# A change to a kernel

A Trainium2 kernel in raw Bass. Each change is traced through the code before it is run; then its result is given, and at the end why.

## The inputs

From the reference program:

~~~python
kernel_name = 'mk_prb_d1_jaxref_r8_612c96'
~~~

The reference program's inputs, by name, type and shape:

~~~text
L0_attn_x: float32 [16, 512, 128]
L0_attn_W_B: float32 [128, 128]
L0_attn_b_B: float32 [128]
L0_attn_W_C: float32 [128, 128]
L0_attn_b_C: float32 [128]
L0_attn_W_dt1: float32 [128, 32]
L0_attn_b_dt1: float32 [32]
L0_attn_W_dt2: float32 [32, 128]
L0_attn_b_dt2: float32 [128]
L0_attn_omega_base: float32 [128]
L0_attn_D: float32 [128]
L0_attn_W_out: float32 [128, 128]
L0_attn_b_out: float32 [128]
L0_ffn_W1: float32 [8, 128, 512]
L0_ffn_b1: float32 [8, 512]
L0_ffn_W2: float32 [8, 512, 128]
L0_ffn_b2: float32 [8, 128]
L0_ffn_Wg: float32 [128, 8]
L0_ffn_bg: float32 [8]
~~~

## The kernel

This version passes the check below. Parts that the changes do not touch are left out, as marked.

~~~python
from contextlib import ExitStack
import concourse.bass as bass
from concourse import mybir
ALU = mybir.AluOpType
ACT = mybir.ActivationFunctionType
F32 = mybir.dt.float32
F16 = mybir.dt.float16
BF16 = mybir.dt.bfloat16
I32 = mybir.dt.int32
U32 = mybir.dt.uint32
AX = mybir.AxisListType.X
RMAX = bass.bass_isa.ReduceOp.max
P = 128
B, SEQ, D = 16, 512, 128
TOK = B * SEQ
TPB = SEQ // P
T = B * TPB
E, FF, K = 8, 512, 2
CH = FF // P
RANK = 32
TILE = 512
GROUPS = TILE // P
N_TILES = K * TOK // TILE + E - 1
ROWS = N_TILES * TILE
ROW = D + 1
NOWHERE = 65535
ROUND = 1.5 * 2.0 ** 23
TWO_PI = 6.283185
U = 4
def need(eng, sem, count):
    if isinstance(count, int) and count <= 0:
        return
    eng.wait_ge(sem, count)
def steps(eng, n, body, unroll=U, peel=1, between=None, done=0):
    for j in range(done, peel * unroll):
        body(j // unroll, j % unroll)
    if between:
        between()
    with eng.Fori(peel, n // unroll) as k:
        for q in range(unroll):
            body(k, q)
    for j in range(n // unroll * unroll, n):
        body(j // unroll, j % unroll)
def program(nc, x, W_B, b_B, W_C, b_C, W_dt1, b_dt1, W_dt2, b_dt2, omega, D_skip, W_out, b_out,
            W1, b1, W2, b2, Wg, bg, out):
    with ExitStack() as ctx:
        def sb(name, shape, dt=F32):
            return ctx.enter_context(nc.sbuf_tensor(name, shape, dt))
        def sem(name):
            return ctx.enter_context(nc.semaphore(name))
        grouped = nc.dram_tensor("grouped", (ROWS, ROW), F32, kind="Internal").ap()
        expert_out = nc.dram_tensor("expert_out", (K * TOK, D), F32, kind="Internal").ap()
# ... lines 53 to 55 left out
        ps = ctx.enter_context(nc.psum_tensor("ps", [P, 8, 512], F32))
        acc = sb("acc", [P, T, D])
        row = sb("row", [P, T, ROW])
# ... lines 59 to 64 left out
        ident = sb("ident", [P, P])
        before = sb("before", [P, P], BF16)
# ... lines 67 to 70 left out
        wG = sb("wG", [P, E])
        wdt1 = sb("wdt1", [P, RANK])
        wdt1T = sb("wdt1T", [RANK, P])
        wdt2 = sb("wdt2", [RANK, P])
        wdt = sb("wdt", [P, P])
        cols = sb("cols", [P, 8])
        bout = sb("bout", [P, D])
        skip = sb("skip", [P, D])
        bgate = sb("bgate", [P, E])
        b1rows = sb("b1rows", [E * CH, P])
        b1T = sb("b1T", [P, E * CH])
        b2diag = sb("b2diag", [P, TPB, D])
        pT = sb("pT", [P, U, P])
        pTs = sb("pTs", [P, P])
# ... lines 85 to 100 left out
        lg = sb("lg", [P, T, E])
        pr = sb("pr", [P, T, E])
        gw = sb("gw", [P, T, E])
        g1 = sb("g1", [P, T, E])
        g2 = sb("g2", [P, T, E])
        stats = g2[:].rearrange("p t e -> p (t e)")[:, 0:T * 6].rearrange("p (t c) -> p t c", c=6)
        mask16 = sb("mask16", [P, T, E], BF16)
        mx = sb("mx", [P, T])
        sm = sb("sm", [P, T])
        m12 = sb("m12", [P, K, T])
        gk = sb("gk", [P, K, T])
        den = sb("den", [P, T])
        den0 = sb("den0", [P, T])
# ... lines 114 to 117 left out
        skipped = [v[:].rearrange("p t e -> p (t e)").rearrange("p (j d) -> p j d", j=TPB) for v in (lg, pr, gw, g1)]
# ... lines 119 to 125 left out
        def flat(v):
            return v[:].rearrange("p a b -> p (a b)")
# ... lines 128 to 137 left out
        def cut(v, at, n, dt=F32):
            words = n * (2 if dt == F16 else 4) // 4
            w = v[:, at[0]:at[0] + words]
            at[0] += words
            return w.bitcast(dt) if dt != F32 else w
        spent, at, at_spent = row[:].rearrange("p t c -> p (t c)"), [0], [0]
# ... lines 144 to 156 left out
        consts_in, w_in, b2_in, pads_out = sem("consts_in"), sem("w_in"), sem("b2_in"), sem("pads_out")
        pool_const, dve_const = sem("pool_const"), sem("dve_const")
        pe_setup, dve_setup, act_setup = sem("pe_setup"), sem("dve_setup"), sem("act_setup")
        passed = sem("passed")
        stats_done, moment, var_done, rstd_done, xn_done = (sem(n) for n in (
            "stats_done", "moment", "var_done", "rstd_done", "xn_done"))
        turned, xnT2_done, xnT_done, logits_done = (sem(n) for n in (
            "turned", "xnT2_done", "xnT_done", "logits_done"))
        row_done, skip_done, bout_done, bias_done = (sem(n) for n in (
            "row_done", "skip_done", "bout_done", "bias_done"))
        gate, gate_max, gate_exp, gate_mask, ranked, p_ready, p_turned, pT_done, pos_ready, tile_ready = (
            sem(n) for n in ("gate", "gate_max", "gate_exp", "gate_mask", "ranked", "p_ready", "p_turned",
                             "pT_done", "pos_ready", "tile_ready"))
        dest_done, scattered = sem("dest_done"), [sem("scattered0"), sem("scattered1")]
        topsq_done = sem("topsq_done")
        sumsq_done, maxsq_done, scales_done, scale_step, b1max_done = (sem(n) for n in (
# ... lines 173 to 188 left out
        N_CONSTS = 15
        LOADS = 4
        SPL = B // LOADS
        @block.sync
        def _(sp):
            def load_x(i):
                sp.dma_start(acc[:, i * SPL * TPB:(i + 1) * SPL * TPB, :].rearrange("p (b j) d -> p b j d", j=TPB),
                             x_seq[:, i * SPL:(i + 1) * SPL]).then_inc(x_in[i], 16)
# ... lines 197 to 208 left out
            sp.dma_start(grouped.rearrange("(p r) c -> p r c", p=P),
                         padrow[:, None, :].to_broadcast([P, ROWS // P, ROW])).then_inc(pads_out, 16)
            sp.wait_ge(scattered[0], 16 * T)
            sp.wait_ge(scattered[1], 16 * T)
            sp.wait_ge(pads_out, 16)
            def load(k, q):
                j = k * U + q
                need(sp, goes_done, j - U + 1)
                need(sp, xt_done, j - U + 1)
                sp.dma_start(xs[q], grouped[bass.ds(j * TILE, TILE), :].rearrange("(h p) c -> p h c", p=P)
                             ).then_inc(xs_in[q], 16)
# ... lines 220 to 228 left out
                             ).then_inc(back_in[b % (B // 2)], 16)
        @block.gpsimd
        def _(pool):
            nc.gpsimd.memset(ident[:], 0.0)
            nc.gpsimd.memset(ones16[:], 1.0)
            nc.gpsimd.memset(zeros[:], 0.0)
            nc.gpsimd.memset(minus_half[:], -0.5)
            nc.gpsimd.memset(padrow[:], 0.0)
            nc.gpsimd.iota(desc[:], pattern=[[-1, E]], base=E, channel_multiplier=0,
                           allow_small_or_imprecise_dtypes=True)
            nc.gpsimd.iota(jrow[:], pattern=[[1, N_TILES]], base=0, channel_multiplier=0,
                           allow_small_or_imprecise_dtypes=True)
            nc.gpsimd.memset(b2diag[:], 0.0).then_inc(pool_const, 1)
            pool.wait_ge(pool_const, 1)
            nc.gpsimd.affine_select(out=ident[:], in_=ident[:], compare_op=ALU.not_equal, fill=1.0, base=0,
                                    pattern=[[-1, P]], channel_multiplier=1)
            nc.gpsimd.affine_select(out=before[:], in_=ones16[:], compare_op=ALU.is_gt, fill=0.0, base=0,
                                    pattern=[[1, P]], channel_multiplier=-1)
            nc.gpsimd.iota(padrow[:, D:ROW].bitcast(I32), pattern=[[0, 1]], base=NOWHERE,
                           channel_multiplier=0).then_inc(pool_const, 1)
            pool.wait_ge(pool_const, 2)
            def first(k, q):
                t = bass.ds(k * U * TPB, U * TPB)
                pool.wait_ge(var_done, k + 1)
                nc.gpsimd.tensor_tensor(rstd[:, t], vare[:, t], minus_half[:], ALU.pow).then_inc(rstd_done, 1)
            def add_bias(k, q):
                b = k * U + q
                ts = bass.ds(b * TPB, TPB)
                pool.wait_ge(xn_done, TPB * (b + 1))
                pool.sem_inc(passed, 1)
                nc.gpsimd.tensor_tensor(acc[:, ts, :], acc[:, ts, :], bout[:, None, :].to_broadcast([P, TPB, D]),
                                        ALU.add).then_inc(bout_done, 1)
                pool.wait_ge(bout_done, b + 1)
                pool.wait_ge(skip_done, b + 1)
                pool.sem_inc(passed, 1)
                nc.gpsimd.tensor_tensor(acc[:, ts, :], acc[:, ts, :], skipped[q], ALU.add).then_inc(bias_done, 1)
            first(0, 0)
            first(1, 0)
            pool.wait_ge(consts_in, 16 * N_CONSTS)
            add_bias(0, 0)
            add_bias(0, 1)
            first(2, 0)
            add_bias(0, 2)
            add_bias(0, 3)
            first(3, 0)
            steps(pool, B, add_bias, done=U)
            pool.wait_ge(topsq_done, 1)
            nc.gpsimd.partition_all_reduce(maxsq[:], topsq[:], P, RMAX).then_inc(maxsq_done, 1)
            pool.wait_ge(b1max_done, 1)
            nc.gpsimd.partition_all_reduce(b1max[:], b1m[:], P, RMAX).then_inc(maxsq_done, 1)
            for w, (hi, lo) in enumerate(((w1h, w1l), (w2h, w2l))):
                pool.wait_ge(w_high, w + 1)
                nc.gpsimd.tensor_tensor(lo[:], wst[:, w, :], hi[:], ALU.subtract).then_inc(w_low, 1)
            for c in range(K):
                if c:
                    pool.wait_ge(scattered[0], 16 * T)
                nc.gpsimd.iota(row[:, :, D].bitcast(I32).rearrange("p (b j) -> p b j", j=TPB),
                               pattern=[[SEQ, B], [1, TPB]], base=c * TOK, channel_multiplier=TPB
                               ).then_inc(dest_done, 1)
                pool.wait_ge(dest_done, c + 1)
                if c == 0:
                    pool.wait_ge(pads_out, 16)
                    pool.wait_ge(pos_ready, 1)
                for t in range(T):
                    nc.gpsimd.indirect_dma_start(
                        grouped, bass.IndirectOffsetOnAxis(ap=pos[:, c, t:t + 1].bitcast(U32), axis=0),
                        row[:, t, :], None,
                        bounds_check=ROWS - 1, oob_is_err=False).then_inc(scattered[c], 16)
            def scatter(k, q):
                j, u = k * U + q, q % 2
                pool.wait_ge(y_done, j + 1)
                pool.wait_ge(goes_done, j + 1)
                pool.sem_inc(passed, 1)
                for h in range(GROUPS):
                    nc.gpsimd.indirect_dma_start(
                        expert_out, bass.IndirectOffsetOnAxis(ap=goes[:, q, h:h + 1].bitcast(U32), axis=0),
                        ysb[u][:, h, :], None, bounds_check=K * TOK - 1, oob_is_err=False).then_inc(y_out[u], 16)
            steps(pool, N_TILES, scatter)
        @block.tensor
        def _(pe):
            pe.wait_ge(consts_in, 16 * N_CONSTS)
            pe.wait_ge(pool_const, 2)
            nc.tensor.transpose(ps[0:RANK, 0, 0:P], wdt1[:], ident[:])
            nc.tensor.transpose(ps[:, 1, 0:E * CH], b1rows[:], ident[0:E * CH, 0:E * CH]).then_inc(pe_setup, 1)
            pe.wait_ge(act_setup, 1)
            nc.tensor.matmul(ps[:, 2, 0:P], wdt1T[:], wdt2[:], start=True, stop=True)
            nc.tensor.matmul(ps[:, 3, 0:1], wdt2[:], cols[0:RANK, 2:3], start=True, stop=True).then_inc(pe_setup, 1)
            pe.wait_ge(act_setup, 4)
            def logits(k, q):
                b, u = k * U + q, q % 2
                pe.wait_ge(xnT2_done, b + 1)
                for j in range(TPB):
                    mm = nc.tensor.matmul(ps[:, 2, bass.ds((b * TPB + j) * E, E)], xnT2[:, u, j:SEQ:TPB], wG[:],
                                          start=True, stop=True, skip_group_check=True)
                mm.then_inc(logits_done, 1)
            def turn(k, q):
                b, u = k * U + q, q % 2
                need(pe, xnT_done, b - 1)
                pe.wait_ge(xn_done, TPB * (b + 1))
                for j in range(TPB):
                    mm = nc.tensor.transpose(ps[:, u, j * P:(j + 1) * P], xn2[:, u, j, :], ident[:])
                mm.then_inc(turned, 1)
                if isinstance(k, int) and k == 0 and q == 0:
                    return
                logits(*((k, q - 1) if q else (k - 1, U - 1)))
            steps(pe, B, turn)
            logits(B // U - 1, U - 1)
            pe.wait_ge(gate_mask, 1)
            nc.tensor.matmul(ps[:, 3, :], before[:], mask16[:].rearrange("p t e -> p (t e)"), start=True, stop=True)
            nc.tensor.matmul(ps[:, 4, :], ones16[:], mask16[:].rearrange("p t e -> p (t e)"), start=True, stop=True
                             ).then_inc(ranked, 1)
            pe.wait_ge(p_ready, 1)
            for g in range(U):
                mm = nc.tensor.transpose(ps[:, 5, g * P:(g + 1) * P],
                                         gw[:, g * 16:(g + 1) * 16, :].rearrange("p t e -> p (t e)"), ident[:])
            mm.then_inc(p_turned, 1)
            def z(k, q):
                b, u = k * U + q, q % 2
                need(pe, relz_done, b - 1)
                need(pe, absz_done, b - 1)
                nc.tensor.matmul(ps[:, u, :], wdt[:], xnT[:, bass.ds(b, 1), :].rearrange("p a s -> p (a s)"),
                                 start=True, stop=True).then_inc(z_done, 1)
            pe.wait_ge(xnT_done, B)
            steps(pe, B, z)
            pe.wait_ge(b2_in, 16 * (T // U))
            pe.wait_ge(bias_done, B)
            pe.wait_ge(pos_ready, 1)
            def project(k, q):
                b, u = k * U + q, q % 2
                need(pe, acc_done, b - 1)
                if q == 0:
                    pe.wait_ge(pTs_done, k + 1)
                bank = ps[:, 6 + u, :]
                rows = slice(q * TPB * E, (q + 1) * TPB * E)
                nc.tensor.matmul(bank, pTs[rows, :], b2diag[rows].rearrange("p j d -> p (j d)"),
                                 start=True, stop=False, skip_group_check=True)
                nc.tensor.matmul(bank, ident[:], acc[:, bass.ds(b * TPB, TPB), :].rearrange("p j d -> p (j d)"),
                                 start=False, stop=False, skip_group_check=True)
                pe.wait_ge(ret_done, b + 1)
                for j in range(TPB):
                    mm = nc.tensor.matmul(ps[:, 6 + u, j * D:(j + 1) * D], ret[:, u, j:SEQ:TPB], wO[:],
                                          start=False, stop=(j == TPB - 1), skip_group_check=True)
                mm.then_inc(out_done, 1)
            def write_read(k, q):
                b, u = k * U + q, q % 2
                need(pe, content_done, b - 1)
                need(pe, ret_done, b - 1)
                xb = xnT[:, bass.ds(b, 1), :].rearrange("p a s -> p (a s)")
                nc.tensor.matmul(ps[:, 2 + u, :], wB[:], xb, start=True, stop=True)
                nc.tensor.matmul(ps[:, 4 + u, :], wC[:], xb, start=True, stop=True).then_inc(bc_done, 1)
                if isinstance(k, int) and k == 0 and q == 0:
                    return
                project(*((k, q - 1) if q else (k - 1, U - 1)))
            steps(pe, B, write_read)
            def turn_tile(k, q):
                j, u = k * U + q, q % 2
                pe.wait_ge(xs_in[q], 16 * (k + 1))
                for h in range(GROUPS):
                    mm = nc.tensor.transpose(ps[:, u, h * P:(h + 1) * P], xs[q][:, h, 0:D], ident[:])
                mm.then_inc(xt_done, 1)
            def weights_of(k, q):
                return pe.value_load(tile_column[0:1, bass.ds(k * U + q, 1)], min_val=0, max_val=(E - 1) * FF)
            def layer1(k, q, w0):
                j, u = k * U + q, q % 2
                pe.wait_ge(xl_done, j + 1)
                need(pe, gelu_done, CH * j)
                for c in range(CH):
                    o = ps[:, 2 + c, :]
                    hi, lo = (w[:, bass.ds(w0 + c * P, P)] for w in (w1h, w1l))
                    nc.tensor.matmul(o, hi, xh[q], start=True, stop=False)
                    nc.tensor.matmul(o, hi, xl[q], start=False, stop=False)
                    nc.tensor.matmul(o, lo, xh[q], start=False, stop=True).then_inc(l1_done, 1)
            def layer2(k, q, w0):
                j, u = k * U + q, q % 2
                pe.wait_ge(hl_done, CH * (j + 1))
                for h in range(GROUPS):
                    o = ps[:, 6 + u, h * D:(h + 1) * D]
                    for c in range(CH):
                        hi, lo = (w[:, bass.ds(w0 + c * D, D)] for w in (w2h, w2l))
                        a, b = (v[u][:, c, h * P:(h + 1) * P] for v in (hh, hl))
                        nc.tensor.matmul(o, a, hi, start=(c == 0), stop=False, skip_group_check=True)
                        nc.tensor.matmul(o, a, lo, start=False, stop=False, skip_group_check=True)
                        mm = nc.tensor.matmul(o, b, hi, start=False, stop=(c == CH - 1), skip_group_check=True)
                mm.then_inc(l2_done, 1)
            column = [None, None]
            def tile_step(k, q):
# ... lines 415 to 420 left out
                next_column = None if last else weights_of(k, q + 1)
                if not (isinstance(k, int) and k * U + q + 2 >= N_TILES):
                    turn_tile(*((k, q + 2) if q + 2 < U else (k + 1, q + 2 - U)))
                if not (isinstance(k, int) and k == 0 and q == 0):
                    layer2(*((k, q - 1) if q else (k - 1, U - 1)), column[0])
                column[:] = column[1], next_column
            turn_tile(0, 0)
            turn_tile(0, 1)
            project(B // U - 1, U - 1)
            pe.wait_ge(w_low, 2)
            pe.wait_ge(w_high, 2)
            pe.wait_ge(tile_ready, 1)
            steps(pe, N_TILES, tile_step)
            layer2((N_TILES - 1) // U, (N_TILES - 1) % U, column[0])
        @block.scalar
        def _(act):
            def col(i, v, n=P):
                act.dma_start(cols[0:n, i:i + 1], v.rearrange("(a b) -> a b", b=1)).then_inc(consts_in, 16)
            for i, v, n in ((0, b_B, P), (1, b_C, P), (2, b_dt1, RANK), (3, b_dt2, P), (4, omega, P)):
                col(i, v, n)
            for dst, src in ((wB, W_B), (wC, W_C), (wO, W_out), (wG, Wg), (wdt1, W_dt1), (wdt2, W_dt2)):
                act.dma_start(dst[:], src).then_inc(consts_in, 16)
            act.dma_start(b1rows[:], b1.rearrange("e (c f) -> (e c) f", f=P)).then_inc(consts_in, 16)
            act.dma_start(bout[:], b_out.partition_broadcast(P)).then_inc(consts_in, 16)
            act.dma_start(skip[:], D_skip.partition_broadcast(P)).then_inc(consts_in, 16)
            act.dma_start(bgate[:], bg.partition_broadcast(P)).then_inc(consts_in, 16)
            act.wait_ge(pe_setup, 1)
            nc.scalar.copy(wdt1T[:], ps[0:RANK, 0, 0:P]).then_inc(act_setup, 1)
            nc.scalar.copy(b1T[:], ps[:, 1, 0:E * CH]).then_inc(act_setup, 1)
            act.wait_ge(pe_setup, 2)
            nc.scalar.copy(wdt[:], ps[:, 2, 0:P]).then_inc(act_setup, 1)
            nc.scalar.activation(cols[:, 5:6], ps[:, 3, 0:1], ACT.Identity, bias=cols[:, 3:4]).then_inc(act_setup, 1)
            def keep(k, q):
                b, u = k * U + q, q % 2
                act.wait_ge(turned, b + 1)
                need(act, logits_done, b - 1)
                nc.scalar.copy(row[:, bass.ds(b * TPB, TPB), 0:D], xn2[:, u]).then_inc(row_done, 1)
                t = ps[:, u, :].rearrange("p (j n) -> p n j", j=TPB)
                nc.scalar.copy(xnT2[:, u, :].rearrange("p (n j) -> p n j", j=TPB), t).then_inc(xnT2_done, 1)
                nc.scalar.copy(xnT[:, bass.ds(b, 1), :].rearrange("p a (n j) -> p (a n) j", j=TPB), t
                               ).then_inc(xnT_done, 1)
                if not (isinstance(k, int) and k == 0):
                    square(b - U)
            def square(piece):
                nc.scalar.activation(squares[:, bass.ds(piece, 1), :].rearrange("p a n -> p (a n)"),
                                     shared[:, bass.ds(piece * SEQ, SEQ)], ACT.Square,
                                     accum_out=sumsq[:, bass.ds(piece, 1)]).then_inc(sumsq_done, 1)
            def weights_in():
                act.wait_ge(w_in, 32)
            steps(act, B, keep, between=weights_in)
            for piece in range(B - U, B):
                square(piece)
            act.wait_ge(gate_max, 1)
            nc.scalar.activation(pr[:], lg[:], ACT.Exp).then_inc(gate_exp, 1)
            act.wait_ge(scales_done, 1)
            act.wait_ge(sumsq_done, B)
            for w, hi in enumerate((w1h, w2h)):
                nc.scalar.activation(wst[:, w, :], wst[:, w, :], ACT.Copy, scale=scl[:, w:w + 1]).then_inc(w_scaled, 1)
                act.wait_ge(w_scaled, w + 1)
                nc.scalar.copy(hi[:], wst[:, w, :]).then_inc(w_high, 1)
            act.wait_ge(p_turned, 1)
            nc.scalar.copy(pT[:].rearrange("p g n -> p (g n)"), ps[:, 5, :]).then_inc(pT_done, 1)
            nc.scalar.preload_act_table_set("natural_log_exp_and_others")
            act.wait_ge(tile_ready, 1)
            def softplus(k, q):
                b, u = k * U + q, q % 2
                act.wait_ge(z_done, b + 1)
                need(act, exp_done, b - 1)
                nc.scalar.activation(absz[:, u, :], ps[:, u, :], ACT.Abs, bias=cols[:, 5:6]).then_inc(absz_done, 1)
                need(act, sum_done, b - 1)
                nc.scalar.activation(relz[:, u, :], ps[:, u, :], ACT.Relu, bias=cols[:, 5:6]).then_inc(relz_done, 1)
                act.wait_ge(absz_done, b + 1)
                need(act, ln_done, b - 1)
                nc.scalar.activation(ex[:, u, :], absz[:, u, :], ACT.Exp, scale=-1.0).then_inc(exp_done, 1)
                act.wait_ge(exp_done, b + 1)
                nc.scalar.activation(lnz[:, u, :], ex[:, u, :], ACT.Ln, bias=1.0).then_inc(ln_done, 1)
            steps(act, B, softplus)
            nc.scalar.preload_act_table(ACT.Sin)
            def waves(k, q):
                b, u = k * U + q, q % 2
                act.wait_ge(phase_done, b + 1)
                need(act, q2_done, b - 1)
                need(act, q1_done, b - 1)
                f = phase[:, bass.ds(b, 1), :].rearrange("p a s -> p (a s)")
                nc.scalar.activation(sn[:, u, :], f, ACT.Sin, scale=TWO_PI).then_inc(sin_done, 1)
                nc.scalar.activation(ab[:, u, :], f, ACT.Abs).then_inc(ab_done, 1)
                act.wait_ge(ab_done, b + 1)
                nc.scalar.activation(cs[:, u, :], ab[:, u, :], ACT.Sin, scale=-TWO_PI, bias=cols[:, 7:8]
                                     ).then_inc(cos_done, 1)
                if q == 0:
                    need(act, out_done, b)
                    nc.scalar.copy(pTs[:], pT[:, bass.ds(k, 1), :].rearrange("p a n -> p (a n)")).then_inc(pTs_done, 1)
                if not (isinstance(k, int) and k == 0 and q == 0):
                    keep_out(*((k, q - 1) if q else (k - 1, U - 1)))
            def keep_out(k, q):
                b, u = k * U + q, q % 2
                act.wait_ge(out_done, b + 1)
                nc.scalar.copy(acc[:, bass.ds(b * TPB, TPB), :].rearrange("p j d -> p (j d)"), ps[:, 6 + u, :]
                               ).then_inc(acc_done, 1)
            act.wait_ge(phase_done, B)
            act.wait_ge(ln_done, B)
            act.wait_ge(pT_done, 1)
            steps(act, B, waves)
            nc.scalar.preload_act_table(ACT.Gelu)
# ... lines 525 to 527 left out
            def high(k, q):
                j, u = k * U + q, q % 2
                act.wait_ge(xt_done, j + 1)
                need(act, l1_done, CH * (j - 3))
                nc.scalar.copy(xh[q], ps[:, u, 0:TILE]).then_inc(xh_done, 1)
            def gelu(k, q):
                j, u = k * U + q, q % 2
                e = act.value_load(tile_expert[0:1, bass.ds(j, 1)], min_val=0, max_val=E - 1)
                need(act, hl_done, CH * (j - 1))
                for c in range(CH):
                    act.wait_ge(l1_done, CH * j + c + 1)
                    nc.scalar.activation(gel[u][:, c, :], ps[:, 2 + c, :],
                                         ACT.Gelu, bias=b1T[:, bass.ds(e * CH + c, 1)], scale=scl[:, 2:3]
                                         ).then_inc(gelu_done, 1)
            def result(k, q):
                j, u = k * U + q, q % 2
                act.wait_ge(l2_done, j + 1)
                need(act, y_out[u], 16 * GROUPS * (2 * k + q // 2))
                nc.scalar.activation(ysb[u].rearrange("p h d -> p (h d)"), ps[:, 6 + u, 0:GROUPS * D], ACT.Copy,
                                     scale=scl[:, 4:5]).then_inc(y_done, 1)
            def tile_step(k, q):
                gelu(k, q)
                if not (isinstance(k, int) and k * U + q + 2 >= N_TILES):
                    high(*((k, q + 2) if q + 2 < U else (k + 1, q + 2 - U)))
                if not (isinstance(k, int) and k == 0 and q == 0):
                    result(*((k, q - 1) if q else (k - 1, U - 1)))
            act.wait_ge(tile_ready, 1)
            high(0, 0)
            high(0, 1)
            keep_out(B // U - 1, U - 1)
            steps(act, N_TILES, tile_step)
            result((N_TILES - 1) // U, (N_TILES - 1) % U)
            for b in range(B):
                act.wait_ge(add1_done, b + 1)
                act.dma_start(out_seq[:, b], acc[:, b * TPB:(b + 1) * TPB, :]).then_inc(stored, 16)
            act.wait_ge(stored, 16 * B)
        @block.vector
        def _(dve):
            def norm(k, q):
# ... lines 567 to 570 left out
                dve.wait_ge(rstd_done, k + 1)
                for j in range(TPB):
                    t = b * TPB + j
                    nc.vector.tensor_scalar(xn2[:, u, j, :], acc[:, bass.ds(t, 1), :].rearrange("p a d -> p (a d)"),
                                            mean[:, bass.ds(t, 1)], rstd[:, bass.ds(t, 1)], ALU.subtract, ALU.mult
                                            ).then_inc(xn_done, 1)
                need(dve, bias_done, b - U + 1)
                dve.wait_ge(xn_done, TPB * (b + 1))
                nc.vector.tensor_tensor(skipped[q], xn2[:, u], skip[:, None, :].to_broadcast([P, TPB, D]), ALU.mult
                                        ).then_inc(skip_done, 1)
            def moments(k, _):
                dve.wait_ge(x_in[k], 16)
                for i in range(U * TPB):
                    t = k * U * TPB + i
                    mm = nc.vector.bn_stats(stats[:, bass.ds(t, 1), :].rearrange("p a c -> p (a c)"),
                                            acc[:, bass.ds(t, 1), :].rearrange("p a d -> p (a d)"))
                mm.then_inc(stats_done, 1)
                dve.wait_ge(stats_done, k + 1)
                ts = bass.ds(k * U * TPB, U * TPB)
                m_even, s_even, m_odd, s_odd = (stats[:, ts, i:i + 1].rearrange("p t a -> p (t a)") for i in (1, 2, 4, 5))
                nc.vector.tensor_tensor(mean[:, ts], m_even, m_odd, ALU.add)
                nc.vector.tensor_tensor(gap[:, ts], m_even, m_odd, ALU.subtract)
                nc.vector.tensor_tensor(vare[:, ts], s_even, s_odd, ALU.add).then_inc(moment, 1)
                dve.wait_ge(moment, 2 * k + 1)
                nc.vector.tensor_scalar(mean[:, ts], mean[:, ts], 0.5, None, ALU.mult)
# ... lines 596 to 598 left out
                dve.wait_ge(moment, 2 * k + 2)
                nc.vector.tensor_tensor(vare[:, ts], vare[:, ts], gap[:, ts], ALU.add).then_inc(var_done, 1)
            moments(0, 0)
            moments(1, 0)
            dve.wait_ge(consts_in, 16 * N_CONSTS)
            norm(0, 0)
            norm(0, 1)
# ... lines 606 to 610 left out
            V = nc.vector
            n_gate = [0]
            def link(ins):
                n_gate[0] += 1
                ins.then_inc(gate, 1)
                dve.wait_ge(gate, n_gate[0])
            def over_e(v):
                return v[:, :, None].to_broadcast([P, T, E])
            dve.wait_ge(act_setup, 4)
            V.tensor_reduce(b1m[:], b1T[:], AX, ALU.max, apply_absolute_value=True).then_inc(b1max_done, 1)
            dve.wait_ge(sumsq_done, B)
            V.tensor_reduce(topsq[:], sumsq[:].rearrange("p (w n) -> p w n", w=2), AX, ALU.max).then_inc(topsq_done, 1)
            dve.wait_ge(logits_done, B)
            dve.wait_ge(bias_done, B)
            dve.wait_ge(pool_const, 2)
            dve.wait_ge(consts_in, 16 * N_CONSTS)
            link(V.memset(cols[:, 7:8], 1.5707963))
            link(V.tensor_scalar(cols[:, 6:7], cols[:, 4:5], 1.0 / 6.283185307179586, None, ALU.mult))
            link(V.tensor_tensor(lg[:], ps[:, 2, :].rearrange("p (t e) -> p t e", e=E),
                                 bgate[:, None, :].to_broadcast([P, T, E]), ALU.add))
            link(V.tensor_reduce(mx[:], lg[:], AX, ALU.max))
            V.tensor_tensor(lg[:], lg[:], over_e(mx[:]), ALU.subtract).then_inc(gate_max, 1)
            n_scale = [0]
            def scale(ins):
                n_scale[0] += 1
                ins.then_inc(scale_step, 1)
                dve.wait_ge(scale_step, n_scale[0])
# ... lines 638 to 657 left out
            for c, one_hot in ((0, g1), (1, g2)):
# ... lines 659 to 663 left out
                if c == 0:
                    rest = lg
                    link(V.scalar_tensor_tensor(out=lg[:].rearrange("p t e -> p (t e)"),
                                                in0=g1[:].rearrange("p t e -> p (t e)"), scalar=-2.0,
                                                in1=pr[:].rearrange("p t e -> p (t e)"), op0=ALU.mult, op1=ALU.add))
            V.tensor_tensor(mask16[:], g1[:], g2[:], ALU.add).then_inc(gate_mask, 1)
            dve.wait_ge(gate_mask, 1)
            link(V.tensor_tensor(den[:], m12[:, 0, :], m12[:, 1, :], ALU.add))
            link(V.tensor_scalar(den0[:], den[:], 0.0, None, ALU.is_equal))
            link(V.tensor_tensor(den[:], den[:], den0[:], ALU.add))
            link(V.reciprocal(den[:], den[:]))
            link(V.tensor_tensor(gk[:, 0, :], m12[:, 0, :], den[:], ALU.mult))
            link(V.tensor_tensor(gk[:, 1, :], m12[:, 1, :], den[:], ALU.mult))
            link(V.tensor_tensor(pr[:], pr[:], mask16[:], ALU.mult))
            V.tensor_tensor(gw[:], pr[:], over_e(den[:]), ALU.mult).then_inc(p_ready, 1)
            dve.wait_ge(p_ready, 1)
            dve.wait_ge(ranked, 1)
            dve.wait_ge(row_done, B)
            dve.wait_ge(turned, B)
            link(V.tensor_copy(tot, ps[:, 4, :].rearrange("p (t e) -> p e t", e=E)))
            for e in range(E):
                i = V.tensor_tensor_scan(cum[:, e, :], tot[:, e, :], zeros[:, 0:T], 0.0, ALU.add, ALU.add)
# ... lines 686 to 701 left out
            V.tensor_copy(pos[:], posf[:]).then_inc(pos_ready, 1)
            link(V.tensor_tensor(past, jrow[:, :, None].to_broadcast([P, N_TILES, E]),
                                 ends[:, None, :].to_broadcast([P, N_TILES, E]), ALU.is_ge))
            link(V.tensor_reduce(tile_e[:], past, AX, ALU.add))
            V.tensor_scalar(tile_expert[:], tile_e[:], float(E - 1), None, ALU.min)
            V.tensor_scalar(tile_column[:], tile_e[:], float(E - 1), float(FF), ALU.min, ALU.mult).then_inc(tile_ready, 1)
            w_turn = cols[:, 6:7]
            def total(k, q):
                b, u = k * U + q, q % 2
                dve.wait_ge(ln_done, b + 1)
                dve.wait_ge(relz_done, b + 1)
                need(dve, phase_done, b - 1)
                V.tensor_tensor_scan(steps_sum[u], relz[:, u, :], lnz[:, u, :], 0.0, ALU.add, ALU.add
                                     ).then_inc(sum_done, 1)
            def to_phase(k, q):
                b, u = k * U + q, q % 2
                dve.wait_ge(sum_done, b + 1)
                need(dve, t2, b)
                V.tensor_scalar(turns, steps_sum[u], w_turn, ROUND, ALU.mult, ALU.add).then_inc(t1, 1)
                if not (isinstance(k, int) and k * U + q + 1 == B):
                    total(*((k, q + 1) if q + 1 < U else (k + 1, 0)))
                dve.wait_ge(t1, b + 1)
                need(dve, phase_done, b)
                V.tensor_scalar(whole, turns, ROUND, None, ALU.subtract).then_inc(t2, 1)
                dve.wait_ge(t2, b + 1)
                V.scalar_tensor_tensor(out=phase[:, bass.ds(b, 1), :].rearrange("p a s -> p (a s)"),
                                       in0=steps_sum[u], scalar=w_turn, in1=whole, op0=ALU.mult, op1=ALU.subtract
                                       ).then_inc(phase_done, 1)
            dve.wait_ge(p_turned, 1)
            dve.wait_ge(w_low, 2)
            total(0, 0)
            for j in range(U):
                to_phase(0, j)
            with dve.Fori(1, B // U - 1) as k:
                for q in range(U):
# ... lines 737 to 739 left out
            def write(k, q):
                b, u = k * U + q, q % 2
                xb = xnT[:, bass.ds(b, 1), :].rearrange("p a s -> p (a s)")
                dve.wait_ge(bc_done, b + 1)
                V.scalar_tensor_tensor(out=content, in0=ps[:, 2 + u, :], scalar=cols[:, 0:1], in1=xb,
                                       op0=ALU.add, op1=ALU.mult).then_inc(content_done, 1)
            def recall(k, q):
                b, u = k * U + q, q % 2
                dve.wait_ge(content_done, b + 1)
                dve.wait_ge(cos_done, b + 1)
                V.tensor_tensor(p1, content, cs[:, u, :], ALU.mult).then_inc(p1_done, 1)
                V.tensor_tensor(p2, content, sn[:, u, :], ALU.mult).then_inc(p2_done, 1)
                dve.wait_ge(p1_done, b + 1)
                need(dve, ret_done, b)
                V.tensor_tensor_scan(m1, p1, zeros[:], 0.0, ALU.add, ALU.add).then_inc(m1_done, 1)
                dve.wait_ge(p2_done, b + 1)
                V.tensor_tensor_scan(m2, p2, zeros[:], 0.0, ALU.add, ALU.add).then_inc(m2_done, 1)
                dve.wait_ge(m1_done, b + 1)
                V.tensor_tensor(q1, m1, cs[:, u, :], ALU.mult).then_inc(q1_done, 1)
                dve.wait_ge(m2_done, b + 1)
                V.tensor_tensor(q2, m2, sn[:, u, :], ALU.mult).then_inc(q2_done, 1)
                if not (isinstance(k, int) and k * U + q + 1 == B):
                    write(*((k, q + 1) if q + 1 < U else (k + 1, 0)))
                dve.wait_ge(q2_done, b + 1)
                dve.wait_ge(q1_done, b + 1)
                V.tensor_tensor(qs, q1, q2, ALU.add).then_inc(qs_done, 1)
                dve.wait_ge(qs_done, b + 1)
                need(dve, out_done, b - 1)
                V.scalar_tensor_tensor(out=ret[:, u, :], in0=ps[:, 4 + u, :], scalar=cols[:, 1:2], in1=qs,
                                       op0=ALU.add, op1=ALU.mult).then_inc(ret_done, 1)
            dve.wait_ge(phase_done, B)
            write(0, 0)
            for j in range(U):
                recall(0, j)
            with dve.Fori(1, B // U - 1) as k:
                for q in range(U):
                    recall(k, q)
            for j in range(U):
                recall(B // U - 1, j)
            def low(k, q):
                j, u = k * U + q, q % 2
                dve.wait_ge(xh_done, j + 1)
                need(dve, l1_done, CH * (j - 3))
                V.tensor_tensor(xl[q], ps[:, u, 0:TILE], xh[q], ALU.subtract).then_inc(xl_done, 1)
            def keep_goes(k, q):
                dve.wait_ge(xs_in[q], 16 * (k + 1))
                need(dve, y_out[q % 2], 16 * GROUPS * (2 * k + q // 2 - 1))
                V.tensor_copy(goes[:, q, :], xs[q][:, :, D].bitcast(I32)).then_inc(goes_done, 1)
            def hidden(k, q):
                j, u = k * U + q, q % 2
                need(dve, l2_done, j - 1)
                for c in range(CH):
                    dve.wait_ge(gelu_done, CH * j + c + 1)
                    g, a, b = (v[u][:, c, :] for v in (gel, hh, hl))
                    V.tensor_scalar(a, g, scl[:, 3:4], None, ALU.mult).then_inc(hh_done, 1)
                    dve.wait_ge(hh_done, CH * j + c + 1)
                    V.scalar_tensor_tensor(out=b, in0=g, scalar=scl[:, 3:4], in1=a, op0=ALU.mult, op1=ALU.subtract
                                           ).then_inc(hl_done, 1)
            def tile_step(k, q):
                if not (isinstance(k, int) and k * U + q + 1 >= N_TILES):
                    keep_goes(*((k, q + 1) if q + 1 < U else (k + 1, 0)))
                hidden(k, q)
                if not (isinstance(k, int) and k * U + q + 2 >= N_TILES):
                    low(*((k, q + 2) if q + 2 < U else (k + 1, q + 2 - U)))
# ... lines 804 to 820 left out
_INS = ["x", "W_B", "b_B", "W_C", "b_C", "W_dt1", "b_dt1", "W_dt2", "b_dt2", "omega_base", "D", "W_out", "b_out"]
_FFN = ["W1", "b1", "W2", "b2", "Wg", "bg"]
def kernel(**inputs):
# ... lines 824 to 829 left out
    for name in ["L0_attn_" + n for n in _INS] + ["L0_ffn_" + n for n in _FFN]:
# ... lines 831 to 834 left out
        args.append(nc.dram_tensor("in_" + name, a.shape, _mybir.dt.from_np(a.dtype), kind="ExternalInput").ap())
    out = nc.dram_tensor("out_0", (TOK, D), F32, kind="ExternalOutput").ap()
# ... lines 837 to 840 left out
~~~

## The check

Each version is built for the chip and then run in the instruction-level simulator with its race detector on. The run must end, and the outputs must be finite and agree with the reference within bounds. A version can fail by a data race, a semaphore race, a deadlock, NaN or inf, wrong values, a read of memory that it has not written, or a refusal by the build. The simulator fills memory that was never written with NaN and refuses most reads of bytes that still belong to an earlier tile.

## Change 1, to the kernel above

~~~diff
--- before.py
+++ after.py
@@ -75,6 +75,7 @@
         wdt = sb("wdt", [P, P])
         cols = sb("cols", [P, 8])
         bout = sb("bout", [P, D])
+        first_row = sb("first_row", [P, P])
         skip = sb("skip", [P, D])
         bgate = sb("bgate", [P, E])
         b1rows = sb("b1rows", [E * CH, P])
@@ -104,6 +105,7 @@
         g1 = sb("g1", [P, T, E])
         g2 = sb("g2", [P, T, E])
         stats = g2[:].rearrange("p t e -> p (t e)")[:, 0:T * 6].rearrange("p (t c) -> p t c", c=6)
+        gates = g2
         mask16 = sb("mask16", [P, T, E], BF16)
         mx = sb("mx", [P, T])
         sm = sb("sm", [P, T])
@@ -162,8 +164,7 @@
             "stats_done", "moment", "var_done", "rstd_done", "xn_done"))
         turned, xnT2_done, xnT_done, logits_done = (sem(n) for n in (
             "turned", "xnT2_done", "xnT_done", "logits_done"))
-        row_done, skip_done, bout_done, bias_done = (sem(n) for n in (
-            "row_done", "skip_done", "bout_done", "bias_done"))
+        row_done, skip_done, skipped_added = (sem(n) for n in ("row_done", "skip_done", "skipped_added"))
         gate, gate_max, gate_exp, gate_mask, ranked, p_ready, p_turned, pT_done, pos_ready, tile_ready = (
             sem(n) for n in ("gate", "gate_max", "gate_exp", "gate_mask", "ranked", "p_ready", "p_turned",
                              "pT_done", "pos_ready", "tile_ready"))
@@ -232,6 +233,7 @@
             nc.gpsimd.memset(ident[:], 0.0)
             nc.gpsimd.memset(ones16[:], 1.0)
             nc.gpsimd.memset(zeros[:], 0.0)
+            nc.gpsimd.memset(first_row[:], 0.0)
             nc.gpsimd.memset(minus_half[:], -0.5)
             nc.gpsimd.memset(padrow[:], 0.0)
             nc.gpsimd.iota(desc[:], pattern=[[-1, E]], base=E, channel_multiplier=0,
@@ -240,6 +242,7 @@
                            allow_small_or_imprecise_dtypes=True)
             nc.gpsimd.memset(b2diag[:], 0.0).then_inc(pool_const, 1)
             pool.wait_ge(pool_const, 1)
+            nc.gpsimd.memset(first_row[0:1, :], 1.0)
             nc.gpsimd.affine_select(out=ident[:], in_=ident[:], compare_op=ALU.not_equal, fill=1.0, base=0,
                                     pattern=[[-1, P]], channel_multiplier=1)
             nc.gpsimd.affine_select(out=before[:], in_=ones16[:], compare_op=ALU.is_gt, fill=0.0, base=0,
@@ -251,27 +254,21 @@
                 t = bass.ds(k * U * TPB, U * TPB)
                 pool.wait_ge(var_done, k + 1)
                 nc.gpsimd.tensor_tensor(rstd[:, t], vare[:, t], minus_half[:], ALU.pow).then_inc(rstd_done, 1)
-            def add_bias(k, q):
+            def add_skipped(k, q):
                 b = k * U + q
                 ts = bass.ds(b * TPB, TPB)
-                pool.wait_ge(xn_done, TPB * (b + 1))
-                pool.sem_inc(passed, 1)
-                nc.gpsimd.tensor_tensor(acc[:, ts, :], acc[:, ts, :], bout[:, None, :].to_broadcast([P, TPB, D]),
-                                        ALU.add).then_inc(bout_done, 1)
-                pool.wait_ge(bout_done, b + 1)
                 pool.wait_ge(skip_done, b + 1)
                 pool.sem_inc(passed, 1)
-                nc.gpsimd.tensor_tensor(acc[:, ts, :], acc[:, ts, :], skipped[q], ALU.add).then_inc(bias_done, 1)
+                nc.gpsimd.tensor_tensor(acc[:, ts, :], acc[:, ts, :], skipped[q], ALU.add).then_inc(skipped_added, 1)
             first(0, 0)
             first(1, 0)
-            pool.wait_ge(consts_in, 16 * N_CONSTS)
-            add_bias(0, 0)
-            add_bias(0, 1)
+            add_skipped(0, 0)
+            add_skipped(0, 1)
             first(2, 0)
-            add_bias(0, 2)
-            add_bias(0, 3)
+            add_skipped(0, 2)
+            add_skipped(0, 3)
             first(3, 0)
-            steps(pool, B, add_bias, done=U)
+            steps(pool, B, add_skipped, done=U)
             pool.wait_ge(topsq_done, 1)
             nc.gpsimd.partition_all_reduce(maxsq[:], topsq[:], P, RMAX).then_inc(maxsq_done, 1)
             pool.wait_ge(b1max_done, 1)
@@ -337,11 +334,6 @@
             nc.tensor.matmul(ps[:, 3, :], before[:], mask16[:].rearrange("p t e -> p (t e)"), start=True, stop=True)
             nc.tensor.matmul(ps[:, 4, :], ones16[:], mask16[:].rearrange("p t e -> p (t e)"), start=True, stop=True
                              ).then_inc(ranked, 1)
-            pe.wait_ge(p_ready, 1)
-            for g in range(U):
-                mm = nc.tensor.transpose(ps[:, 5, g * P:(g + 1) * P],
-                                         gw[:, g * 16:(g + 1) * 16, :].rearrange("p t e -> p (t e)"), ident[:])
-            mm.then_inc(p_turned, 1)
             def z(k, q):
                 b, u = k * U + q, q % 2
                 need(pe, relz_done, b - 1)
@@ -350,8 +342,14 @@
                                  start=True, stop=True).then_inc(z_done, 1)
             pe.wait_ge(xnT_done, B)
             steps(pe, B, z)
+            pe.wait_ge(p_ready, 1)
+            for g in range(U):
+                mm = nc.tensor.transpose(ps[:, 5, g * P:(g + 1) * P],
+                                         gates[:, g * 16:(g + 1) * 16, :].rearrange("p t e -> p (t e)"), ident[:])
+            mm.then_inc(p_turned, 1)
+            pe.wait_ge(pT_done, 1)
             pe.wait_ge(b2_in, 16 * (T // U))
-            pe.wait_ge(bias_done, B)
+            pe.wait_ge(skipped_added, B)
             pe.wait_ge(pos_ready, 1)
             def project(k, q):
                 b, u = k * U + q, q % 2
@@ -362,6 +360,8 @@
                 rows = slice(q * TPB * E, (q + 1) * TPB * E)
                 nc.tensor.matmul(bank, pTs[rows, :], b2diag[rows].rearrange("p j d -> p (j d)"),
                                  start=True, stop=False, skip_group_check=True)
+                nc.tensor.matmul(bank, first_row[:], bout[:, None, :].to_broadcast([P, TPB, D]),
+                                 start=False, stop=False, skip_group_check=True)
                 nc.tensor.matmul(bank, ident[:], acc[:, bass.ds(b * TPB, TPB), :].rearrange("p j d -> p (j d)"),
                                  start=False, stop=False, skip_group_check=True)
                 pe.wait_ge(ret_done, b + 1)
@@ -424,9 +424,9 @@
                 if not (isinstance(k, int) and k == 0 and q == 0):
                     layer2(*((k, q - 1) if q else (k - 1, U - 1)), column[0])
                 column[:] = column[1], next_column
+            project(B // U - 1, U - 1)
             turn_tile(0, 0)
             turn_tile(0, 1)
-            project(B // U - 1, U - 1)
             pe.wait_ge(w_low, 2)
             pe.wait_ge(w_high, 2)
             pe.wait_ge(tile_ready, 1)
@@ -460,7 +460,9 @@
                 nc.scalar.copy(xnT[:, bass.ds(b, 1), :].rearrange("p a (n j) -> p (a n) j", j=TPB), t
                                ).then_inc(xnT_done, 1)
                 if not (isinstance(k, int) and k == 0):
-                    square(b - U)
+                    square((k - 1) * (U + 1) + q)
+                    if q == U - 1:
+                        square((k - 1) * (U + 1) + U)
             def square(piece):
                 nc.scalar.activation(squares[:, bass.ds(piece, 1), :].rearrange("p a n -> p (a n)"),
                                      shared[:, bass.ds(piece * SEQ, SEQ)], ACT.Square,
@@ -468,8 +470,7 @@
             def weights_in():
                 act.wait_ge(w_in, 32)
             steps(act, B, keep, between=weights_in)
-            for piece in range(B - U, B):
-                square(piece)
+            square(B - 1)
             act.wait_ge(gate_max, 1)
             nc.scalar.activation(pr[:], lg[:], ACT.Exp).then_inc(gate_exp, 1)
             act.wait_ge(scales_done, 1)
@@ -478,8 +479,6 @@
                 nc.scalar.activation(wst[:, w, :], wst[:, w, :], ACT.Copy, scale=scl[:, w:w + 1]).then_inc(w_scaled, 1)
                 act.wait_ge(w_scaled, w + 1)
                 nc.scalar.copy(hi[:], wst[:, w, :]).then_inc(w_high, 1)
-            act.wait_ge(p_turned, 1)
-            nc.scalar.copy(pT[:].rearrange("p g n -> p (g n)"), ps[:, 5, :]).then_inc(pT_done, 1)
             nc.scalar.preload_act_table_set("natural_log_exp_and_others")
             act.wait_ge(tile_ready, 1)
             def softplus(k, q):
@@ -495,6 +494,8 @@
                 act.wait_ge(exp_done, b + 1)
                 nc.scalar.activation(lnz[:, u, :], ex[:, u, :], ACT.Ln, bias=1.0).then_inc(ln_done, 1)
             steps(act, B, softplus)
+            act.wait_ge(p_turned, 1)
+            nc.scalar.copy(pT[:].rearrange("p g n -> p (g n)"), ps[:, 5, :]).then_inc(pT_done, 1)
             nc.scalar.preload_act_table(ACT.Sin)
             def waves(k, q):
                 b, u = k * U + q, q % 2
@@ -552,9 +553,9 @@
                 if not (isinstance(k, int) and k == 0 and q == 0):
                     result(*((k, q - 1) if q else (k - 1, U - 1)))
             act.wait_ge(tile_ready, 1)
+            keep_out(B // U - 1, U - 1)
             high(0, 0)
             high(0, 1)
-            keep_out(B // U - 1, U - 1)
             steps(act, N_TILES, tile_step)
             result((N_TILES - 1) // U, (N_TILES - 1) % U)
             for b in range(B):
@@ -574,7 +575,7 @@
                     nc.vector.tensor_scalar(xn2[:, u, j, :], acc[:, bass.ds(t, 1), :].rearrange("p a d -> p (a d)"),
                                             mean[:, bass.ds(t, 1)], rstd[:, bass.ds(t, 1)], ALU.subtract, ALU.mult
                                             ).then_inc(xn_done, 1)
-                need(dve, bias_done, b - U + 1)
+                need(dve, skipped_added, b - U + 1)
                 dve.wait_ge(xn_done, TPB * (b + 1))
                 nc.vector.tensor_tensor(skipped[q], xn2[:, u], skip[:, None, :].to_broadcast([P, TPB, D]), ALU.mult
                                         ).then_inc(skip_done, 1)
@@ -621,7 +622,7 @@
             dve.wait_ge(sumsq_done, B)
             V.tensor_reduce(topsq[:], sumsq[:].rearrange("p (w n) -> p w n", w=2), AX, ALU.max).then_inc(topsq_done, 1)
             dve.wait_ge(logits_done, B)
-            dve.wait_ge(bias_done, B)
+            dve.wait_ge(skipped_added, B)
             dve.wait_ge(pool_const, 2)
             dve.wait_ge(consts_in, 16 * N_CONSTS)
             link(V.memset(cols[:, 7:8], 1.5707963))
@@ -668,15 +669,6 @@
                                                 in1=pr[:].rearrange("p t e -> p (t e)"), op0=ALU.mult, op1=ALU.add))
             V.tensor_tensor(mask16[:], g1[:], g2[:], ALU.add).then_inc(gate_mask, 1)
             dve.wait_ge(gate_mask, 1)
-            link(V.tensor_tensor(den[:], m12[:, 0, :], m12[:, 1, :], ALU.add))
-            link(V.tensor_scalar(den0[:], den[:], 0.0, None, ALU.is_equal))
-            link(V.tensor_tensor(den[:], den[:], den0[:], ALU.add))
-            link(V.reciprocal(den[:], den[:]))
-            link(V.tensor_tensor(gk[:, 0, :], m12[:, 0, :], den[:], ALU.mult))
-            link(V.tensor_tensor(gk[:, 1, :], m12[:, 1, :], den[:], ALU.mult))
-            link(V.tensor_tensor(pr[:], pr[:], mask16[:], ALU.mult))
-            V.tensor_tensor(gw[:], pr[:], over_e(den[:]), ALU.mult).then_inc(p_ready, 1)
-            dve.wait_ge(p_ready, 1)
             dve.wait_ge(ranked, 1)
             dve.wait_ge(row_done, B)
             dve.wait_ge(turned, B)
@@ -705,6 +697,14 @@
             link(V.tensor_reduce(tile_e[:], past, AX, ALU.add))
             V.tensor_scalar(tile_expert[:], tile_e[:], float(E - 1), None, ALU.min)
             V.tensor_scalar(tile_column[:], tile_e[:], float(E - 1), float(FF), ALU.min, ALU.mult).then_inc(tile_ready, 1)
+            link(V.tensor_tensor(den[:], m12[:, 0, :], m12[:, 1, :], ALU.add))
+            link(V.tensor_scalar(den0[:], den[:], 0.0, None, ALU.is_equal))
+            link(V.tensor_tensor(den[:], den[:], den0[:], ALU.add))
+            link(V.reciprocal(den[:], den[:]))
+            link(V.tensor_tensor(gk[:, 0, :], m12[:, 0, :], den[:], ALU.mult))
+            link(V.tensor_tensor(gk[:, 1, :], m12[:, 1, :], den[:], ALU.mult))
+            link(V.tensor_tensor(pr[:], pr[:], mask16[:], ALU.mult))
+            V.tensor_tensor(gates[:], pr[:], over_e(den[:]), ALU.mult).then_inc(p_ready, 1)
             w_turn = cols[:, 6:7]
             def total(k, q):
                 b, u = k * U + q, q % 2
@@ -727,7 +727,7 @@
                 V.scalar_tensor_tensor(out=phase[:, bass.ds(b, 1), :].rearrange("p a s -> p (a s)"),
                                        in0=steps_sum[u], scalar=w_turn, in1=whole, op0=ALU.mult, op1=ALU.subtract
                                        ).then_inc(phase_done, 1)
-            dve.wait_ge(p_turned, 1)
+            dve.wait_ge(p_ready, 1)
             dve.wait_ge(w_low, 2)
             total(0, 0)
             for j in range(U):
@@ -768,6 +768,7 @@
                 V.scalar_tensor_tensor(out=ret[:, u, :], in0=ps[:, 4 + u, :], scalar=cols[:, 1:2], in1=qs,
                                        op0=ALU.add, op1=ALU.mult).then_inc(ret_done, 1)
             dve.wait_ge(phase_done, B)
+            dve.wait_ge(p_turned, 1)
             write(0, 0)
             for j in range(U):
                 recall(0, j)
~~~

### Trace

1. Hunks in order.
- New SBUF tensor `first_row` [P, P], F32, 512 bytes per partition.
- `gates = g2`, a new name for bytes that `stats` also uses.
- `bout_done` and `bias_done` go; `skipped_added` comes.
- Pool: zero memset of `first_row`, then ones in partition 0 after `pool_const` 1.
- Pool: `add_bias` becomes `add_skipped`, with no `bout` add, no `xn_done` wait and no `consts_in` wait.
- PE: four gate transposes into bank 5 move behind `steps(pe, B, z)` and read `gates`; a `pT_done` wait is added.
- PE `project`: an extra matmul `first_row` by `bout` into bank 6+u.
- PE: the last `project` moves before `turn_tile(0, 0)`.
- ACT: new placement of the `square` pieces; the `pT` copy moves behind softplus; the last `keep_out` moves before `high`.
- DVE: waits renamed; the `den`/`gk`/gates block moves behind `tile_ready`; `p_turned` before `total` becomes `p_ready`, and `p_turned` is awaited before `write(0, 0)`.

2. `first_row`: who writes it before PE reads? The zero memset precedes `nc.gpsimd.memset(b2diag[:], 0.0).then_inc(pool_const, 1)`, and `pool.wait_ge(pool_const, 1)` comes before the partition-0 memset. That memset covers partition 0, the same Q7 core's share in both. The following iota raises `pool_const` to 2, and PE starts with `pe.wait_ge(pool_const, 2)`. The layout matches that of `ident`, whose second write is also between the two counts. The partition-0 write is two instructions before the counted iota; core 0 executes its share in sequence, so its part of the iota comes after its part of the memset.

3. Value of the new matmul. `lhsT.T @ rhs` with only row 0 of `first_row` equal to one gives out[m, n] = bout[0, n]. `bout` comes from `b_out.partition_broadcast(P)`, so row 0 is the bias. The rhs has 4 x 128 = 512 columns with a zero step over j, against a bank of 512 columns: one bank, fp32 on both sides, K = 128. Does the 3-D rhs against a 2-D output matter to the builder? Counts agree, and an operand is start address plus step/count pairs, so a zero step is encodable. A shape equality assertion is not visible; some risk remains there.

4. Accumulation flags in `project`. First matmul `start=True` over the whole bank, K = 32 rows; the new one `start=False`, then identity times `acc`, then four pieces. The group's bits are all set by the first matmul on 512 columns and 128 partitions, so the new one adds. The sum is pTs·b2 + bout + acc(with skipped) + ret·wO; earlier `bout` sat in `acc`. Same total, counted once.

5. `bout` load before PE's read: `consts_in` gets 5 + 6 + 4 = 15 DMAs, `N_CONSTS = 15`, and PE waits for 240 at its start. Pool no longer reads `bout`, so its dropped wait takes nothing with it.

6. Is the `acc` update on Pool still behind `norm`'s reads? For b = 0: DVE reads `acc` in four `tensor_scalar`s that raise `xn_done` to 4, waits `dve.wait_ge(xn_done, TPB * (b + 1))`, then `skip_done` 1. Pool waits `skip_done` 1. So the removed `xn_done` wait is implied, for b = 15 as well (`xn_done` 64, `skip_done` 16). Slot reuse of `skipped[q]`: at b = 4, DVE needs `skipped_added` 1, that is, block 0 consumed. Each count has one incrementing engine.

7. `square` pieces. `steps(act, B, keep)` peels k = 0, then k = 1..3. k = 1: pieces 0, 1, 2, 3 and 4; k = 2: 5..8 and 9; k = 3: 10..13 and 14. Then `square(B - 1)` is 15. All 16 pieces once, `sumsq_done` 16. The first piece runs after `between=weights_in`, so the weights have landed. Each piece writes its own `squares` slot and `sumsq` column; the aliasing of `squares` is left out.

8. DVE order. `mask16` is awaited, the rank work runs, `tile_ready`, then `den` from `m12`, `pr * mask16`, and gates into `g2`. Does anything between overwrite `pr` or `m12`? Lines 686 to 701 are left out, and earlier `pr` was dead there; the printed lines write only `tot`, `cum`, `pos`, `past`, `tile_e`, `tile_expert`, `tile_column`. No printed conflict. `g2` must be dead as the one-hot: its consumers for `mask16` are awaited, and `pos_ready` is raised before the gates write on the same engine, with links between. Pool does not read `g2`; PE reads `mask16`.

9. ACT may begin softplus at `tile_ready`, before `p_ready`. Do `absz`, `relz`, `ex`, `lnz` share bytes with `pr`, `g2` or `m12`? Their definitions are left out. Before, ACT's `p_turned` wait covered this as well. `total(0, 0)` on DVE writes `steps_sum`, and the old `p_turned` wait ahead of it hints at a share with `gw`; moving gates to `g2` removes PE's late read of `gw`. The printed lines show no clash.

10. Deadlock around the moved transposes. PE runs z(0..15): z(2) needs `relz_done` 1 and `absz_done` 1. ACT softplus b = 2 needs `sum_done` 1, from `total(0, 0)`, which now sits behind `p_ready` (DVE's own) and `w_low` 2. `w_low` follows ACT's `w_high`, before softplus. Had DVE still awaited `p_turned` there, it would be a cycle; the diff moved it. After z(15), PE waits `p_ready` 1, transposes, `p_turned` 1. ACT after softplus(15) waits it, copies, `pT_done` 1. PE passes `pT_done`. DVE passes `phase_done` 16 and `p_turned`, then `write(0, 0)` awaits `bc_done` 1 from `write_read(0, 0)`. ACT `waves` awaits `phase_done`. No cycle.

11. Bank 5: PE writes it with transposes, ACT reads it, and the next PE writer is `wC` at b = 1 (`4 + u`), behind `pe.wait_ge(pT_done, 1)`. Meanwhile ACT and PE touched banks 0 and 1 for z, and DVE read bank 4 (`tot`). Banks 2 to 4 are re-used after `pos_ready`; DVE's bank reads precede that. No bank has two engines unordered.

12. Tail. PE `project(3, 3)` needs `ret_done` 16 and `acc_done` 14. ACT in `waves` (b = 15) ran `keep_out` for b = 14, needing `out_done` 15, issued inside `write_read` b = 15. Then ACT `keep_out(3, 3)` waits `out_done` 16, which PE now issues before its tile transposes. `high(0, 0)` waits `xt_done` 1 afterwards. DVE `low` waits `xh_done` after its recalls. SP's `xs` loads depend on `scattered` and, from j = 4, on later counts. `layer2` tile 1 into bank 7 needs `hl_done` 8, hence a gelu after ACT's `keep_out`. Closed.

13. Space: +512 bytes per partition; the total cannot be formed from the printed lines.

14. Weighing. Nothing printed fails. The riskiest new access is PE's late read of `gates` in `g2` while softplus and phase work run; the printed closing lines are `pe.wait_ge(p_ready, 1)` before it and `dve.wait_ge(p_turned, 1)` before `write(0, 0)`. Left-out aliases with `pr` or `g2`, which would give a race or wrong values, are the residual risk. The forecast is a pass.

Verdict before the run: it passes the check (chance of passing: 76 in 100).

### Result

The version passed the check.

## Why change 1 passed

A near version failed with a data race:

~~~text
PsumBankConflict: PSUM bank conflict (core 0): PE WRITE(ps) and the earlier PE WRITE(ps) both use PSUM bank 7, partitions 0-31, and nothing orders them: the earlier instruction is PE instruction #168 and engine PE is only synchronized with PE instructions through #158. PSUM collision: two Tensor Engine matmuls from different row tiles (stationary operands at SBUF partitions 32 and 0, tiling mode 32x128) write the same PSUM bank quadrant (partitions 0-127 and 0-127) without ordering. The PE array runs different row tiles of one tiling mode concurrently; on trn2 this is NRT error 1004 (PSUM_COLLISION) at 4 or more fp32 columns per matmul and silently wrong sums at 1-2 columns.
[cut]
~~~

From that version to this one:

~~~diff
--- before.py
+++ after.py
@@ -75,6 +75,6 @@
         wdt = sb("wdt", [P, P])
         cols = sb("cols", [P, 8])
-        bout = sb("bout", [1, D])
-        ones_row = sb("ones_row", [1, P])
+        bout = sb("bout", [P, D])
+        first_row = sb("first_row", [P, P])
         skip = sb("skip", [P, D])
         bgate = sb("bgate", [P, E])
@@ -234,5 +234,5 @@
             nc.gpsimd.memset(ones16[:], 1.0)
             nc.gpsimd.memset(zeros[:], 0.0)
-            nc.gpsimd.memset(ones_row[:], 1.0)
+            nc.gpsimd.memset(first_row[:], 0.0)
             nc.gpsimd.memset(minus_half[:], -0.5)
             nc.gpsimd.memset(padrow[:], 0.0)
@@ -243,4 +243,5 @@
             nc.gpsimd.memset(b2diag[:], 0.0).then_inc(pool_const, 1)
             pool.wait_ge(pool_const, 1)
+            nc.gpsimd.memset(first_row[0:1, :], 1.0)
             nc.gpsimd.affine_select(out=ident[:], in_=ident[:], compare_op=ALU.not_equal, fill=1.0, base=0,
                                     pattern=[[-1, P]], channel_multiplier=1)
@@ -360,5 +361,5 @@
                 nc.tensor.matmul(bank, pTs[rows, :], b2diag[rows].rearrange("p j d -> p (j d)"),
                                  start=True, stop=False, skip_group_check=True)
-                nc.tensor.matmul(bank, ones_row[:], bout[:, None, :].to_broadcast([1, TPB, D]),
+                nc.tensor.matmul(bank, first_row[:], bout[:, None, :].to_broadcast([P, TPB, D]),
                                  start=False, stop=False, skip_group_check=True)
                 nc.tensor.matmul(bank, ident[:], acc[:, bass.ds(b * TPB, TPB), :].rearrange("p j d -> p (j d)"),
@@ -441,5 +442,5 @@
                 act.dma_start(dst[:], src).then_inc(consts_in, 16)
             act.dma_start(b1rows[:], b1.rearrange("e (c f) -> (e c) f", f=P)).then_inc(consts_in, 16)
-            act.dma_start(bout[:], b_out.rearrange("(a b) -> a b", a=1)).then_inc(consts_in, 16)
+            act.dma_start(bout[:], b_out.partition_broadcast(P)).then_inc(consts_in, 16)
             act.dma_start(skip[:], D_skip.partition_broadcast(P)).then_inc(consts_in, 16)
             act.dma_start(bgate[:], bg.partition_broadcast(P)).then_inc(consts_in, 16)
~~~

The weakest place is the bias matmul that `project` puts behind `nc.tensor.matmul(bank, pTs[rows, :], ...)`. That first matmul contracts over 32 partitions starting at `q * TPB * E`, so for q = 1 it is the row tile at partition 32, writing bank 7.

The near version followed it with `ones_row[:]`, one partition at start 0: row tile 0, same 32x128 mode, same bank. Its message names this shape: stationary operands at partitions 32 and 0, bank 7, no ordering. No semaphore stands between the two.

Here `first_row[:]` spans 128 partitions, so the bias matmul is not another 32-row tile. It is a full-height matmul, as `ident[:]` is, and in the earlier passing kernel `ident[:]` was what followed the `pTs` matmul directly.

The deciding rule is in the message: different row tiles of one tiling mode run concurrently and may not write one bank quadrant unordered. The Trainium skill's PSUM page agrees and leaves synchronization to software. That a full-height matmul is ordered behind a 32-row one is likely, from the message's words "of one tiling mode" and from the pass.

The value stays right because rows 1 to 127 of `first_row` are zero, and `partition_broadcast(P)` fills every row of `bout` they multiply.

On a chip. No chip run of this version is shown, and a pass in the simulator leaves that open.

The trace in hindsight. The forecast was right. Step 4 was nearest the cause: it recorded "K = 32 rows" for the first matmul, and step 3 "K = 128" for the new one, but neither asked which row tiles share the bank. Step 11 compared only engines with each other ("two engines unordered"), so PE against PE stayed open.

Step 2 is false in "two instructions before the counted iota": two `affine_select` instructions stand between, so the memset is three before; the order argument holds.

The pass settles step 3's doubt about the 3-D zero-step operand, and for the checker the alias doubts of steps 8 and 9, which rested on left-out lines. Step 9's reading that the old wait "hints at a share" was a guess.

To carry over. When a matmul is added to an accumulation group holding a 32-row matmul at a nonzero start partition, check the new stationary operand's row tile: a short operand of the same tiling mode at another start partition writes the same bank from a different row tile, with nothing ordering the two unless a wait or an explicit drain stands between them.
